# A change to a kernel

A Trainium2 kernel in Tile for eight cores. Each change is traced through the code before it is run; then its result is given, and at the end why.

## The inputs

From the reference program:

~~~python
kernel_name = 'mk_adj_preln_d2_adj_r2_c40eba'
_drawn_inputs = setup_float32
def setup_float32(seed: int=0):
    np.random.seed(seed)
    _w = jnp.asarray
    def _rec_inputs():
        import jax
        import jax.numpy as jnp
        _gk = jax.random.key(0)
        x = -0.0002037 + 1 * jax.random.normal(jax.random.fold_in(_gk, 1), (5000, 128), jnp.float32)
        _a = jax.random.bernoulli(jax.random.fold_in(_gk, 2), 0.0032, (5000, 5000))
        _af = _a.astype(jnp.float32)
        adj = _af
        return (x, adj)
    x, adj = _rec_inputs()
    def _L0_gnn_setup():
        import jax, jax.numpy as jnp
        import numpy as np
        N = 5000
        F = 128
        C = 16
        AL = 0.1
        EPS = 1e-12
        key = jax.random.key(0)
        k1, k2, k3, k4 = jax.random.split(key, 4)
        A = (jax.random.uniform(k1, (N, N)) > 0.99).astype(jnp.float32)
        x = jax.random.normal(k2, (N, F), dtype=jnp.float32)
        h0 = jax.random.normal(k3, (N, F), dtype=jnp.float32)
        labels = jax.random.randint(k4, (N,), 0, C)
        y = jax.nn.one_hot(labels, C, dtype=jnp.float32)
        return {'input': x, 'A': A, 'h0': h0, 'y': y}
    _L0_gnn_all = _L0_gnn_setup()
    _L0_gnn_in = {k: v for k, v in _L0_gnn_all.items() if k in ('h0', 'y')}
    del _L0_gnn_all
    def _L1_gnn_setup():
        import jax, jax.numpy as jnp
        import numpy as np
        N = 4096
        D = 128
        ALPHA = 0.2
        NEG_INF = -9000000000000000.0
        key = jax.random.key(0)
        k1, k2, k3, k4, k5, k6 = jax.random.split(key, 6)
        inputs = jax.random.normal(k1, (N, D), dtype=jnp.float32)
        adj = (jax.random.uniform(k2, (N, N)) < 32.0 / N).astype(jnp.float32)
        adj = jnp.maximum(adj, jnp.eye(N, dtype=jnp.float32))
        cmt_weight = jax.random.uniform(k3, (N, 1), dtype=jnp.float32)
        W = jax.random.normal(k4, (D, D), dtype=jnp.float32) * (1.0 / np.sqrt(D))
        a1 = jax.random.normal(k5, (D, 1), dtype=jnp.float32) * 0.1
        a2 = jax.random.normal(k6, (D, 1), dtype=jnp.float32) * 0.1
        return {'inputs': inputs, 'adj': adj, 'cmt_weight': cmt_weight, 'W': W, 'a1': a1, 'a2': a2}
    _L1_gnn_all = _L1_gnn_setup()
    _L1_gnn_in = {k: v for k, v in _L1_gnn_all.items() if k in ('cmt_weight', 'W', 'a1', 'a2')}
    del _L1_gnn_all
    return {'x': x, 'adj': adj, 'L0_gnn_h0': _L0_gnn_in['h0'], 'L0_gnn_y': _L0_gnn_in['y'], 'L1_gnn_cmt_weight': _L1_gnn_in['cmt_weight'], 'L1_gnn_W': _L1_gnn_in['W'], 'L1_gnn_a1': _L1_gnn_in['a1'], 'L1_gnn_a2': _L1_gnn_in['a2']}
def setup_float32(seed=0):
    import zlib
    import numpy as np
    out = dict(_drawn_inputs(seed))
    spreads = {}
    factors = {'L1_gnn_a1': 3.676}
    for name, (base, spread) in spreads.items():
        noise = np.random.default_rng([zlib.crc32(name.encode()), seed]).standard_normal(out[name].shape)
        drawn = base * np.exp(spread * noise) if base else spread * noise
        out[name] = jnp.asarray(drawn.astype(out[name].dtype))
    for name, factor in factors.items():
        out[name] = (out[name] * factor).astype(out[name].dtype)
    return out
def setup_inputs():
    return {k: jnp.asarray(v).astype(jnp.bfloat16) for k, v in setup_float32(0).items()}
~~~

## The kernel

This version passes the check below.

~~~python
import math
from contextlib import ExitStack
import concourse.bass as bass
from concourse import mybir
from concourse.masks import make_identity
AF = mybir.ActivationFunctionType
ALU = mybir.AluOpType
AX = mybir.AxisListType
BF = mybir.dt.bfloat16
F32 = mybir.dt.float32
U16 = mybir.dt.uint16
ET = mybir.EngineType
N, D, C = 5000, 128, 16
NT, NB, P = 40, 5, 128
NR = 8
OWN = NB * P
LAST = N - OWN
JL = NT - NB
DUP = NT * P - N
PW = 136
HW_ = PW // 2
F0 = 40.0
RMAX = math.exp(0.8 * F0)
FSAFE = 39.0
EPS = 1e-5
TINY = 1e-30
RW = 64
E1 = 3
def input_shard_spec():
    return {}
def kernel(tc, ins, outs):
    nc = tc.nc
    V, S, G, T = nc.vector, nc.scalar, nc.gpsimd, nc.tensor
    x, adj, h0, y = ins["x"], ins["adj"], ins["L0_gnn_h0"], ins["L0_gnn_y"]
    W, a1, a2 = ins["L1_gnn_W"], ins["L1_gnn_a1"], ins["L1_gnn_a2"]
    out = outs[0]
    pid = nc.partition_id()
    base = nc.s_assert_within(pid * OWN - (pid // 7) * DUP, 0, LAST,
                              skip_runtime_bounds_check_because="4480 - 120 is the largest value, at pid 7")
    def rows(t):
        return t[bass.ds(base, OWN), :].rearrange("(b p) f -> p b f", p=P)
    with (
        tc.sbuf_pool(name="cst", bufs=1) as cst,
        tc.sbuf_pool(name="big", bufs=1) as big,
        tc.sbuf_pool(name="sml", bufs=2) as sml,
        tc.tile_pool(name="drm", bufs=1, space=bass.MemoryType.DRAM) as drm,
        tc.psum_pool(name="pst", bufs=1) as pst,
        ExitStack() as late,
        ExitStack() as early,
    ):
        xs = big.tile([P, NB, D], BF, name="xs")
        hown = cst.tile([P, NB, D], BF, name="hown")
        at = big.tile([P, NB, NT, P], BF, name="at")
        ph1 = early.enter_context(tc.sbuf_pool(name="ph1", bufs=1))
        h = ph1.tile([P, NT, D], BF, name="h")
        yt = cst.tile([P, NT, 32], BF, name="yt")
        wn = cst.tile([P, D], BF, name="wn")
        av = cst.tile([P, 2], BF, name="av")
        h0s = cst.tile([P, NB, D], BF, name="h0s")
        V.memset(yt[:], 0.0)
        nc.sync.dma_start(out=xs[:], in_=rows(x))
        nc.scalar.dma_start(out=yt[:, 0:JL, 0:C], in_=y[0:LAST + DUP, :].rearrange("(t p) c -> p t c", p=P))
        nc.scalar.dma_start(out=yt[:, JL:NT, 0:C], in_=y[LAST:N, :].rearrange("(t p) c -> p t c", p=P))
        G.dma_start(out=wn[:], in_=W[:, :])
        G.dma_start(out=av[:, 0:1], in_=a2[:, :])
        G.dma_start(out=av[:, 1:2], in_=a1[:, :])
        S.preload_act_table_set("natural_log_exp_and_others")
        def load_at(b):
            for lo, hi, c in ((0, JL, 0), (JL, NT, LAST)):
                nc.sync.dma_start_transpose(out=at[:, b, lo:hi, :], in_=adj[bass.ds(base + b * P, P), c:c + (hi - lo) * P])
        load_at(0)
        nc.sync.dma_start(out=h0s[:], in_=rows(h0))
        ident = cst.tile([P, P], BF, name="ident")
        tn = cst.tile([P, P], BF, name="tn")
        V.memset(tn[:], TINY * N / P)
        onesb = cst.tile([P, P], BF, name="onesb")
        V.memset(onesb[:], 1.0)
        epst = cst.tile([P, 1], F32, name="epst")
        V.memset(epst[:], EPS)
        lnc = cst.tile([P, 2], F32, name="lnc")
        V.memset(lnc[:, 0:1], math.log(0.8))
        V.memset(lnc[:, 1:2], math.log(0.2))
        negone = cst.tile([P, 1], F32, name="negone")
        V.memset(negone[:], -1.0)
        val = cst.tile([P, NT], BF, name="val")
        V.memset(val[:], 1.0)
        V.memset(val[0:DUP, JL:JL + 1], 0.0)
        vdup = cst.tile([P, RW], BF, name="vdup")
        V.memset(vdup[:], 1.0)
        V.memset(vdup[0:DUP, :], 0.0)
        vown = cst.tile([P, NB], F32, name="vown")
        V.tensor_copy(out=vown[:], in_=val[:, bass.ds(pid * NB, NB)])
        y4 = cst.tile([P, 10, P], BF, name="y4")
        own4 = cst.tile([P, NB, P], BF, name="own4")
        wcat = cst.tile([P, D + 2], BF, name="wcat")
        xh = cst.tile([P, NB, D], F32, name="xh")
        x1 = cst.tile([P, NB, D], F32, name="x1")
        x1p = cst.tile([P, NB, D], F32, name="x1p")
        x1d = drm.tile([NB * P, D], F32, name="x1d")
        payf = [cst.tile([P, n, HW_], F32, name=f"payf{k}") for k, n in enumerate((E1, NB - E1))]
        every = [big.tile([P, NR, n, HW_], F32, name=f"every{k}") for k, n in enumerate((E1, NB - E1))]
        for t in payf:
            V.memset(t[:], 0.0)
        rrow = cst.tile([P, NB, P], BF, name="rrow")
        safe = cst.tile([1, 1], mybir.dt.int32, name="safe")
        fin = [cst.tile([P, n, D], BF, name=f"fin{k}") for k, n in enumerate((3, 2))]
        free = at[:].rearrange("p b t i -> p (b t i)")
        gath = [free[:, 0:3072].rearrange("p (r b f) -> p r b f", r=NR, f=D),
                free[:, 3072:5120].rearrange("p (r b f) -> p r b f", r=NR, f=D)]
        gv = free[:, 5120:11520].rearrange("p (k n) -> p k n", n=NB * P)
        xwv = free[:, 11520:19200].rearrange("p (k n) -> p k n", n=NB * P)
        rlv = free[:, 19200:25600].rearrange("p (k n) -> p k n", n=NB * P)
        mk = big.tile([P, NT, NB, P], BF, name="mk")
        with tc.psum_pool(name="psA", bufs=1) as psA, tc.psum_pool(name="psS", bufs=1) as psS:
            def y_prep():
                for q0, q1 in ((0, 8), (8, 10)):
                    tp = psA.tile([P, 8, P], BF, name="acc", bufs=2)
                    for q in range(q0, q1):
                        T.transpose(tp[:, q - q0, :], yt[:, 4 * q:4 * q + 4, :].rearrange("p a c -> p (a c)"), ident[:])
                    S.activation(out=y4[:, q0:q1, :], in_=tp[:, 0:q1 - q0, :], func=AF.Copy)
                yown = cst.tile([P, NB, 4, 32], BF, name="yown")
                V.tensor_copy(out=yown[:], in_=yt[:, bass.ds(pid * NB, NB), None, :].to_broadcast([P, NB, 4, 32]))
                tp = psA.tile([P, 8, P], BF, name="acc", bufs=2)
                for b in range(NB):
                    T.transpose(tp[:, b, :], yown[:, b, :, :].rearrange("p a c -> p (a c)"), ident[:])
                S.activation(out=own4[:], in_=tp[:, 0:NB, :], func=AF.Copy)
            def w_prep():
                tp = psA.tile([P, 8, P], BF, name="acc", bufs=2)
                T.transpose(tp[:, 0, :], wn[:], ident[:])
                wt = cst.tile([P, P], BF, name="wt")
                V.tensor_copy(out=wt[:], in_=tp[:, 0, :])
                tpf = psA.tile([P, 2], F32, name="acc", bufs=2)
                T.matmul(tpf[:], lhsT=wt[:], rhs=av[:], start=True, stop=True)
                V.tensor_copy(out=wcat[:, 0:D], in_=wn[:])
                V.tensor_copy(out=wcat[:, D:D + 2], in_=tpf[:])
                T.matmul(tpf[0:1, 0:1], lhsT=wcat[:, D:D + 1], rhs=wcat[:, D:D + 1], start=True, stop=True)
                V.tensor_scalar(out=safe[:], in0=tpf[0:1, 0:1], scalar1=FSAFE * FSAFE / D, scalar2=None, op0=ALU.is_le)
            def warm(n):
                wm = psA.tile([P, D], F32, name="acc", bufs=2)
                for _ in range(n):
                    T.matmul(wm[:], lhsT=ident[:], rhs=onesb[:], start=True, stop=True)
            def ln_own():
                st = sml.tile([P, NB, 6], F32, name="st")
                for t in range(NB):
                    V.bn_stats(out=st[:, t, :], in_=xs[:, t, :])
                mv = sml.tile([P, 4, NB], F32, name="mv")
                s, d, m2, _ = (mv[:, k, :] for k in range(4))
                V.tensor_tensor(out=d, in0=st[:, :, 1], in1=st[:, :, 4], op=ALU.subtract)
                V.tensor_tensor(out=m2, in0=st[:, :, 2], in1=st[:, :, 5], op=ALU.add)
                V.tensor_tensor(out=s, in0=st[:, :, 1], in1=st[:, :, 4], op=ALU.add)
                V.tensor_tensor(out=d, in0=d, in1=d, op=ALU.mult)
                V.scalar_tensor_tensor(out=m2, in0=d, scalar=32.0, in1=m2, op0=ALU.mult, op1=ALU.add)
                rs = sml.tile([P, NB], F32, name="rs")
                S.activation(out=rs[:], in_=m2, func=AF.Ln, scale=1.0 / D, bias=epst[:])
                S.activation(out=rs[:], in_=rs[:], func=AF.Exp, scale=-0.5)
                V.tensor_tensor(out=rs[:], in0=rs[:], in1=vown[:], op=ALU.mult)
                nmr = sml.tile([P, NB], F32, name="nmr")
                V.scalar_tensor_tensor(out=nmr[:], in0=s, scalar=-0.5, in1=rs[:], op0=ALU.mult, op1=ALU.mult)
                for t in range(NB):
                    if t < 3:
                        V.tensor_scalar(out=hown[:, t, :], in0=xs[:, t, :], scalar1=rs[:, t:t + 1],
                                        scalar2=nmr[:, t:t + 1], op0=ALU.mult, op1=ALU.add)
                    else:
                        S.activation(out=hown[:, t, :], in_=xs[:, t, :], func=AF.Relu,
                                     scale=rs[:, t:t + 1], bias=nmr[:, t:t + 1])
                V.tensor_scalar(out=hown[:, 0:3, :], in0=hown[:, 0:3, :], scalar1=0.0, scalar2=None, op0=ALU.max)
            LAG = 4
            THIRDS = ((0, 3, 6), (3, 6, 18), (6, 10, 32))
            tiles = {}
            ct = pst.tile([P, 3, 136], F32, name="ct")
            rsums = psA.tile([P, 8, RW], F32, name="rsums")
            def scores(b, t, mid=lambda: None):
                q0, q1, _ = THIRDS[t]
                ss = ph1.tile([P, 16, P], BF, name="ss", bufs=LAG + 2)
                ab = ph1.tile([P, 16, P], BF, name="ab", bufs=LAG)
                tiles[b, t] = ss, ab
                sp = [psS.tile([P, 4, P], F32, name=f"sp{g}") for g in range(4)]
                def half(gs):
                    for q in range(q0, q1):
                        for g in gs:
                            T.matmul(sp[g][:, q - q0, :], lhsT=y4[32 * g:32 * g + 32, q, :],
                                     rhs=own4[32 * g:32 * g + 32, b, :], start=True, stop=True,
                                     tile_position=(32 * g, 0))
                    for g in gs:
                        S.activation(out=ss[:, g:4 * (q1 - q0):4, :], in_=sp[g][:, 0:q1 - q0, :], func=AF.Copy)
                half((0, 1))
                mid()
                half((2, 3))
            def share(b, t):
                q0, q1, p0 = THIRDS[t]
                return q0, q1, p0 + 4 * (b == NB - 1 and t == 2)
            def mult(b, t):
                q0, q1, p0 = share(b, t)
                ss, ab = tiles[b, t]
                n, k = 4 * (q1 - q0), p0 - 4 * q0
                G.tensor_tensor(out=ss[:, k:n, :], in0=ss[:, k:n, :], in1=at[:, b, p0:4 * q1, :], op=ALU.mult)
                V.tensor_tensor(out=ss[:, 0:k, :], in0=ss[:, 0:k, :], in1=at[:, b, 4 * q0:p0, :], op=ALU.mult)
            def absol(b, t):
                q0, q1, _ = THIRDS[t]
                ss, ab = tiles[b, t]
                n = 4 * (q1 - q0)
                V.tensor_scalar(out=ab[:, 0:n, :].bitcast(U16), in0=ss[:, 0:n, :].bitcast(U16),
                                scalar1=0x7FFF, scalar2=None, op0=ALU.bitwise_and)
            def prod(b, t):
                q0, q1, _ = THIRDS[t]
                ss, ab = tiles[b, t]
                if t == 0:
                    tiles[b] = psA.tile([P, D], F32, name="acc", bufs=2), rsums[:, b, :]
                for j in range(4 * q0, 4 * q1):
                    T.matmul(tiles[b][0][:], lhsT=ss[:, j - 4 * q0, :], rhs=h[:, j, :], start=(j == 0), stop=(j == NT - 1))
            def rowsum(b, t):
                q0, q1, _ = THIRDS[t]
                ss, ab = tiles[b, t]
                for j in range(4 * q0, 4 * q1):
                    T.matmul(tiles[b][1], lhsT=ab[:, j - 4 * q0, :], rhs=vdup[:] if j == JL else onesb[:, 0:RW], start=(j == 0), stop=(j == NT - 1))
            def chain(b):
                acc, rsum = tiles[b]
                ri = sml.tile([P, 1], F32, name="ri")
                st = sml.tile([P, 6], F32, name="st2")
                mv = sml.tile([P, 2], F32, name="mv2")
                rs = sml.tile([P, 1], F32, name="rs2")
                rs8 = sml.tile([P, 2], F32, name="rs8")
                ln = sml.tile([P, 1], F32, name="ln")
                rsb = sml.tile([P, 1], BF, name="rsb")
                z = sml.tile([P, D], BF, name="z")
                zt = sml.tile([P, P], BF, name="zt")
                r = sml.tile([P, 1], F32, name="r")
                dd = sml.tile([P, 1], F32, name="dd")
                dg = sml.tile([P, P], BF, name="dg")
                pk, bb = (0, b) if b < E1 else (1, b - E1)
                pay = payf[pk][:].bitcast(BF)
                pf = payf[pk][:, bb, D // 2 + 1:D // 2 + 4]
                held = {}
                def bank():
                    if not held:
                        cb = ct[:, b, :] if b < 3 else psS.tile([P, 512], F32, name=f"sp{b - 3}")
                        held.update(cb=cb, wp=cb[:, 0:D + 2])
                    return held["cb"], held["wp"]
                def s0():
                    V.tensor_scalar(out=ri[:], in0=rsum[:, 0:1], scalar1=1e-12, scalar2=1.0 / 0.9, op0=ALU.max, op1=ALU.mult)
                def s1():
                    V.reciprocal(out=ri[:], in_=ri[:])
                def s2():
                    V.scalar_tensor_tensor(out=x1[:, b, :], in0=acc[:], scalar=ri[:], in1=xh[:, b, :],
                                           op0=ALU.mult, op1=ALU.add)
                    nc.sync.dma_start(out=x1d[b * P:(b + 1) * P, :], in_=x1[:, b, :])
                def s3():
                    V.bn_stats(out=st[:], in_=x1[:, b, :])
                def s4():
                    V.bn_aggr(out=mv[:], in_=st[:])
                def s4a():
                    S.activation(out=ln[:], in_=mv[:, 1:2], func=AF.Ln, bias=epst[:])
                    S.activation(out=rs[:], in_=ln[:], func=AF.Exp, scale=-0.5)
                    S.activation(out=rs8[:, 0:1], in_=ln[:], func=AF.Exp, scale=-0.5, bias=lnc[:, 0:1])
                    S.activation(out=rs8[:, 1:2], in_=ln[:], func=AF.Exp, scale=-0.5, bias=lnc[:, 1:2])
                    if b > 0:
                        S.activation(out=rsb[:], in_=ln[:], func=AF.Exp, scale=-0.5)
                def s5():
                    V.tensor_scalar(out=z[:], in0=x1[:, b, :], scalar1=mv[:, 0:1], scalar2=0.0, op0=ALU.subtract, op1=ALU.max)
                def s5a():
                    if b == 0:
                        V.tensor_tensor(out=rsb[:], in0=rs[:], in1=vown[:, b:b + 1], op=ALU.mult)
                        V.tensor_tensor(out=rs[:], in0=rs[:], in1=vown[:, b:b + 1], op=ALU.mult)
                def s6():
                    cb, wp = bank()
                    T.transpose(cb[:, 0:P // 2].bitcast(BF), z[:], ident[:])
                def s6a():
                    cb, wp = bank()
                    V.tensor_copy(out=zt[:], in_=cb[:, 0:P // 2].bitcast(BF))
                def s7():
                    cb, wp = bank()
                    T.matmul(wp, lhsT=zt[:], rhs=wcat[:], start=True, stop=True)
                    T.matmul(cb[:, D + 2:D + 3], lhsT=z[:], rhs=rsb[:], start=True, stop=True)
                def s7b():
                    cb, wp = bank()
                    S.activation(out=dd[:], in_=wp[:, D:D + 1], func=AF.Exp, scale=rs8[:, 1:2])
                    S.activation(out=r[:], in_=wp[:, D + 1:D + 2], func=AF.Exp, scale=rs8[:, 0:1])
                    S.activation(out=pf[:, 1:2], in_=wp[:, D:D + 1], func=AF.Exp, scale=rs8[:, 0:1])
                    S.activation(out=pf[:, 0:1], in_=wp[:, D:D + 1], func=AF.Copy, scale=rs[:])
                    S.activation(out=pf[:, 2:3], in_=cb[:, D + 2:D + 3], func=AF.Copy)
                    if b > 0:
                        S.activation(out=pay[:, bb, D:D + 1], in_=dd[:], func=AF.Copy)
                def s7a():
                    cb, wp = bank()
                    V.tensor_scalar(out=pay[:, bb, 0:D], in0=wp[:, 0:D], scalar1=rs[:], scalar2=dd[:], op0=ALU.mult, op1=ALU.mult)
                    if b == 0:
                        V.tensor_scalar(out=pay[:, bb, D:D + 1], in0=dd[:], scalar1=vown[:, b:b + 1], scalar2=None, op0=ALU.mult)
                def s8():
                    V.tensor_scalar(out=r[:], in0=r[:], scalar1=RMAX, scalar2=None, op0=ALU.min)
                    V.tensor_scalar(out=dg[:], in0=ident[:], scalar1=r[:], scalar2=None, op0=ALU.mult)
                def s9():
                    cb, wp = bank()
                    T.matmul(cb[:, 0:P], lhsT=onesb[:], rhs=dg[:], start=True, stop=True)
                def s9a():
                    cb, wp = bank()
                    S.activation(out=rrow[:, b, :], in_=cb[:, 0:P], func=AF.Copy)
                return {(1, "v"): s0, (1, "a"): s1, (1, "b"): s2, (1, "c"): s3, (2, "v"): s4, (2, "a"): s5,
                        (3, "m"): s4a, (3, "q"): s6, (3, "c"): s5a, (4, "v"): s6a, (5, "m"): s7, (5, "e"): s7b,
                        (6, "v"): s7a, (6, "a"): s8, (7, "q"): s9, (8, "m"): s9a}
            live = []
            def slot(i, name):
                for i0, c in live:
                    if (i - i0, name) in c:
                        c[i - i0, name]()
            def mask(b, t):
                lo, hi = 4 * THIRDS[t][0], 4 * THIRDS[t][1]
                V.tensor_scalar(out=mk[:, lo:hi, b, :], in0=at[:, b, lo:hi, :], scalar1=0.0, scalar2=None, op0=ALU.is_gt)
            def gprep(b, eng):
                eng.tensor_tensor(out=gv[:, 0:NR, b * P:(b + 1) * P], in0=mk[:, 4::NB, b, :],
                                  in1=rrow[:, b, None, :].to_broadcast([P, NR, P]), op=ALU.mult)
                eng.tensor_tensor(out=gv[:, NR:NR + 2, b * P:(b + 1) * P], in0=mk[:, 3 * NB + 2::4 * NB, b, :],
                                  in1=rrow[:, b, None, :].to_broadcast([P, 2, P]), op=ALU.mult)
            with tc.manual_schedule(engines={ET.PE, ET.Activation, ET.DVE, ET.Pool}):
                make_identity(nc, ident[:])
                ln_own()
                y_prep()
                w_prep()
                with tc.collective(replica_groups=[list(range(8))], shared_outs=[h[:]], sems=1) as ch:
                    ch.remote_dma_broadcast_einops(h[:].rearrange("p (r b) f -> p r b f", r=NR), hown[:],
                                                   remote_sem=ch.sems[0], repeat="R p b f -> S p R b f")
                    ch.wait_inc(ch.sems[0], 16, acquire=[h[:]])
                for b in range(1, NB):
                    load_at(b)
                order = [(b, t) for b in range(NB) for t in range(3)]
                def send(k):
                    cc.remote_dma_broadcast_einops(every[k][:], payf[k][:], remote_sem=cc.sems[k], repeat="R p b f -> S p R b f")
                last = len(order)
                LATE_MASKS = {14: (3, 0), 15: (3, 1), 16: (3, 2), 20: (4, 0), 21: (4, 1), 22: (4, 2)}
                made = 0
                for i in range(last + LAG + 9):
                    lag = LAG if i < 8 else 3 if i < 11 else 2 if i < last else 1
                    done = []
                    while made < min(i - lag + 1, last):
                        done.append(order[made])
                        made += 1
                    def mid():
                        slot(i, "m")
                        for d in done:
                            prod(*d)
                    if i < last:
                        scores(*order[i], mid=mid)
                        for d in done:
                            rowsum(*d)
                    else:
                        for d in done:
                            prod(*d)
                        if not done:
                            slot(i, "m")
                    if i == 3:
                        V.scalar_tensor_tensor(out=xh[:], in0=h0s[:], scalar=0.1, in1=xs[:], op0=ALU.mult, op1=ALU.add)
                    slot(i, "p")
                    slot(i, "v")
                    slot(i, "e")
                    if 1 <= i < last + 1:
                        absol(*order[i - 1])
                    if i >= last and done:
                        for d in done:
                            rowsum(*d)
                        slot(i, "m")
                    slot(i, "a")
                    if i < last:
                        mult(*order[i])
                    slot(i, "b")
                    if 1 <= i < last + 1 and order[i - 1][0] < 3:
                        mask(*order[i - 1])
                    slot(i, "c")
                    live += [(i, chain(b)) for b, t in done if t == 2]
                    slot(i, "q")
                    if i == last:
                        cc = late.enter_context(tc.collective(
                            replica_groups=[list(range(8))], shared_outs=[t[:] for t in every] + gath, sems=4))
                    if i == 17:
                        send(0)
                    if i == 16:
                        gprep(0, G)
                    if i == 17:
                        gprep(1, G)
                    if i == 20:
                        gprep(2, G)
                    if i == 22:
                        send(1)
                    if i in LATE_MASKS:
                        mask(*LATE_MASKS[i])
                    if i == 23:
                        gprep(3, V)
                gprep(4, V)
            nc.sync.dma_start(out=x1p[:], in_=x1d[:].rearrange("(p b) f -> p b f", b=NB))
        with tc.psum_pool(name="ps2", bufs=1, reuse_waits="tile") as ps2:
            for k in range(2):
                cc.wait_inc(cc.sems[k], 16, acquire=[every[k][:]])
            accs = ps2.tile([P, NB, 512], F32, name="accs")
            started = set()
            def gather_rows(w, r, k, t):
                for b in range(NB):
                    T.matmul(accs[:, b, 0:D + 1], lhsT=w[:, b::NB], rhs=every[k][:].bitcast(BF)[:, r, t, 0:D + 1],
                             start=(b not in started), stop=False)
                    started.add(b)
            rr = rrow[:].rearrange("p b i -> p (b i)")
            nx = nr = 0
            for k, n in enumerate((E1, NB - E1)):
                for r in range(NR):
                    for t in range(n):
                        jt = r * NB + k * E1 + t
                        mj = mk[:, jt, :, :].rearrange("p b i -> p (b i)")
                        e = every[k][:, r, t, D // 2 + 2:D // 2 + 3]
                        if k * E1 + t == 4 or (k * E1 + t == 2 and r in (3, 7)):
                            g = gv[:, r if k else NR + r // 4, :]
                            w = rlv[:, nr, :]
                            nr += 1
                            S.activation(out=w, in_=g, func=AF.Relu, scale=e, bias=negone[:])
                            gather_rows(mj, r, k, t)
                        else:
                            w = xwv[:, nx % 12, :]
                            nx += 1
                            V.tensor_scalar(out=w, in0=rr, scalar1=e, scalar2=1.0, op0=ALU.mult, op1=ALU.max)
                            eng = G if k * E1 + t == 1 or (k and r in (1, 4, 6)) else V
                            eng.tensor_tensor(out=w, in0=w, in1=mj, op=ALU.mult)
                        gather_rows(w, r, k, t)
            ut = cst.tile([P, 2], F32, name="ut")
            for k in range(2):
                V.tensor_reduce(out=ut[:, k:k + 1], in_=every[k][:, :, :, D // 2 + 3], axis=AX.XY, op=ALU.add)
            V.tensor_tensor(out=ut[:, 0:1], in0=ut[:, 0:1], in1=ut[:, 1:2], op=ALU.add)
            utb = cst.tile([P, P], BF, name="utb")
            V.tensor_scalar(out=utb[:], in0=onesb[:], scalar1=ut[:, 0:1], scalar2=TINY, op0=ALU.mult, op1=ALU.mult)
            for b in range(NB):
                T.matmul(accs[:, b, 0:D], lhsT=utb[:], rhs=wn[:], start=False, stop=False)
                T.matmul(accs[:, b, D:D + 1], lhsT=tn[:], rhs=onesb[:, 0:1], start=False, stop=True)
            rd = cst.tile([P, NB], F32, name="rd")
            for k, (b0, b1) in enumerate(((0, 3), (3, 5))):
                V.reciprocal(out=rd[:, b0:b1], in_=accs[:, b0:b1, D])
                nu = sml.tile([P, 3, D], F32, name="nu")
                for b in range(b0, b1):
                    S.activation(out=nu[:, b - b0, :], in_=accs[:, b, 0:D], func=AF.Relu, scale=rd[:, b:b + 1])
                V.tensor_tensor(out=fin[k][:], in0=nu[:, 0:b1 - b0, :], in1=x1p[:, b0:b1, :], op=ALU.add)
                cc.remote_dma_broadcast_einops(gath[k], fin[k][:], remote_sem=cc.sems[2 + k], repeat="R p b f -> S p R b f")
            for k, (b0, b1) in enumerate(((0, 3), (3, 5))):
                cc.wait_inc(cc.sems[2 + k], 16, acquire=[gath[k]])
                nb = b1 - b0
                eng = (nc.sync, nc.scalar)[k]
                eng.dma_start(out=out[0:7 * 640, :].rearrange("(r p b) f -> p r b f", r=7, b=NB)[:, :, b0:b1, :],
                              in_=gath[k][:, 0:7, :, :])
                eng.dma_start(out=out[LAST + DUP:N, :].rearrange("(p b) f -> p b f", b=NB)[:, b0:b1, :],
                              in_=gath[k][DUP // NB:P, 7, :, :])
        late.close()
        early.close()
        ok = nc.values_load(safe[0:1, 0:1], min_val=0, max_val=1)
        with tc.If(ok == 0):
            guarded(tc, nc, base, adj, out, x1, wcat, ident, epst, free, mk[:].rearrange("p t b i -> p (t b i)"))
def guarded(tc, nc, base, adj, out, x1, wcat, ident, epst, m1, m2):
    V, S, G, T = nc.vector, nc.scalar, nc.gpsimd, nc.tensor
    with (
        tc.sbuf_pool(name="gs", bufs=1) as gs,
        tc.sbuf_pool(name="gt", bufs=2) as gt,
        tc.psum_pool(name="gp", bufs=1) as gp,
    ):
        own = gs.tile([P, NB, HW_], F32, name="own")
        alls = gs.tile([P, NR, NB, HW_], F32, name="alls")
        res = gs.tile([P, NB, D], BF, name="res")
        allr = m1[:, 20160:25280].rearrange("p (r b f) -> p r b f", r=NR, f=D)
        f1 = gs.tile([P, NB], F32, name="f1")
        idf = gs.tile([P, P], F32, name="idf")
        V.tensor_copy(out=idf[:], in_=ident[:])
        onesf = gs.tile([P, P], F32, name="onesf")
        V.memset(onesf[:], 1.0)
        V.memset(own[:], 0.0)
        for b in range(NB):
            st = gt.tile([P, 6], F32, name="gst")
            V.bn_stats(out=st[:], in_=x1[:, b, :])
            mv = gt.tile([P, 2], F32, name="gmv")
            V.bn_aggr(out=mv[:], in_=st[:])
            rs = gt.tile([P, 1], F32, name="grs")
            S.activation(out=rs[:], in_=mv[:, 1:2], func=AF.Ln, bias=epst[:])
            S.activation(out=rs[:], in_=rs[:], func=AF.Exp, scale=-0.5)
            z = gt.tile([P, D], F32, name="gz")
            V.tensor_scalar(out=z[:], in0=x1[:, b, :], scalar1=mv[:, 0:1], scalar2=rs[:], op0=ALU.subtract, op1=ALU.mult)
            zb = gt.tile([P, D], BF, name="gzb")
            V.tensor_scalar(out=zb[:], in0=z[:], scalar1=0.0, scalar2=None, op0=ALU.max)
            tp = gp.tile([P, P], BF, name="gtp")
            T.transpose(tp[:], zb[:], ident[:])
            zt = gt.tile([P, P], BF, name="gzt")
            V.tensor_copy(out=zt[:], in_=tp[:])
            wp = gp.tile([P, D + 2], F32, name="gwp")
            T.matmul(wp[:], lhsT=zt[:], rhs=wcat[:], start=True, stop=True)
            V.tensor_copy(out=own[:].bitcast(BF)[:, b, 0:D], in_=wp[:, 0:D])
            V.tensor_copy(out=own[:, b, D // 2 + 1:D // 2 + 2], in_=wp[:, D:D + 1])
            V.tensor_copy(out=f1[:, b:b + 1], in_=wp[:, D + 1:D + 2])
        inc = nc.gpsimd.remote_dma_broadcast_local_sem_inc
        with tc.collective(replica_groups=[list(range(8))], shared_outs=[alls[:], allr], sems=4) as c:
            c.remote_dma_broadcast_einops(alls[:], own[:], remote_sem=c.sems[0], local_sem=c.sems[1],
                                          repeat="R p b f -> S p R b f")
            c.wait_inc(c.sems[1], inc, acquire_for_writing=[own[:]], block_collective=True)
            c.wait_inc(c.sems[0], 16, acquire=[alls[:]])
            f2 = m1[:, 5120:5120 + 2 * N].bitcast(F32)
            for jt in range(NT):
                dg = gt.tile([P, P], F32, name="gdg")
                V.tensor_scalar(out=dg[:], in0=idf[:], scalar1=alls[:, jt // NB, jt % NB, D // 2 + 1:D // 2 + 2],
                                scalar2=None, op0=ALU.mult)
                fp = gp.tile([P, P], F32, name="gfp")
                T.matmul(fp[:], lhsT=onesf[:], rhs=dg[:], start=True, stop=True)
                lo = jt * P if jt < JL else LAST + (jt - JL) * P
                S.activation(out=f2[:, lo:lo + P], in_=fp[:], func=AF.Copy)
            e = m2[:, 0:2 * N].bitcast(F32)
            am = m2[:, 2 * N:4 * N].bitcast(F32)
            an = m1[:, 15120:15120 + N]
            wf = m2[:, 4 * N:4 * N + NT * P]
            w = wf.rearrange("p (t i) -> p t i", i=P)
            V.memset(w, 0.0)
            for b in range(NB):
                nc.sync.dma_start(out=an, in_=adj[bass.ds(base + b * P, P), :])
                V.tensor_scalar(out=e, in0=f2, scalar1=f1[:, b:b + 1], scalar2=None, op0=ALU.add)
                V.scalar_tensor_tensor(out=e, in0=e, scalar=0.2, in1=e, op0=ALU.mult, op1=ALU.max)
                V.tensor_scalar(out=am, in0=an, scalar1=0.0, scalar2=None, op0=ALU.is_gt)
                V.tensor_tensor(out=e, in0=e, in1=am, op=ALU.mult)
                V.tensor_scalar(out=am, in0=am, scalar1=1.0, scalar2=9e15, op0=ALU.subtract, op1=ALU.mult)
                V.tensor_tensor(out=e, in0=e, in1=am, op=ALU.add)
                m = gt.tile([P, 1], F32, name="gm")
                V.tensor_reduce(out=m[:], in_=e, axis=AX.X, op=ALU.max)
                V.tensor_scalar(out=m[:], in0=m[:], scalar1=-1.0, scalar2=None, op0=ALU.mult)
                sums = gt.tile([P, 2], F32, name="gsum")
                S.activation(out=wf[:, 0:JL * P], in_=e[:, 0:JL * P], func=AF.Exp, bias=m[:],
                             accum_out=sums[:, 0:1])
                S.activation(out=wf[:, JL * P + DUP:NT * P], in_=e[:, JL * P:N], func=AF.Exp, bias=m[:],
                             accum_out=sums[:, 1:2])
                V.tensor_tensor(out=sums[:, 0:1], in0=sums[:, 0:1], in1=sums[:, 1:2], op=ALU.add)
                V.reciprocal(out=sums[:, 0:1], in_=sums[:, 0:1])
                acc = gp.tile([P, D], F32, name="gacc")
                for q in range(0, NT, 8):
                    tp = gp.tile([P, 8, P], BF, name="gtp8")
                    for k in range(8):
                        T.transpose(tp[:, k, :], w[:, q + k, :], ident[:])
                    wt = gt.tile([P, 8, P], BF, name="gwt")
                    V.tensor_copy(out=wt[:], in_=tp[:])
                    for k in range(8):
                        jt = q + k
                        T.matmul(acc[:], lhsT=wt[:, k, :], rhs=alls[:].bitcast(BF)[:, jt // NB, jt % NB, 0:D],
                                 start=(jt == 0), stop=(jt == NT - 1))
                nu = gt.tile([P, D], F32, name="gnu")
                S.activation(out=nu[:], in_=acc[:], func=AF.Relu, scale=sums[:, 0:1])
                V.tensor_tensor(out=res[:, b, :], in0=nu[:], in1=x1[:, b, :], op=ALU.add)
            c.remote_dma_broadcast_einops(allr, res[:], remote_sem=c.sems[2], local_sem=c.sems[3],
                                          repeat="R p b f -> S p R b f")
            c.wait_inc(c.sems[3], inc, acquire_for_writing=[res[:]], block_collective=True)
            c.wait_inc(c.sems[2], 16, acquire=[allr])
        nc.sync.dma_start(out=out[0:7 * 640, :].rearrange("(r b p) f -> p r b f", r=7, b=NB), in_=allr[:, 0:7, :, :])
        nc.sync.dma_start(out=out[LAST + P:N, :].rearrange("(b p) f -> p b f", p=P), in_=allr[:, 7, 1:NB, :])
        nc.sync.dma_start(out=out[LAST + DUP:LAST + P, :], in_=allr[DUP:P, 7, 0, :])
~~~

## The check

Each version is built for the chip and then run in the instruction-level simulator with its race detector on. The run must end, and the outputs must be finite and agree with the reference within bounds. A version can fail by a data race, a semaphore race, a deadlock, NaN or inf, wrong values, a read of memory that it has not written, or a refusal by the build. The simulator fills memory that was never written with NaN and refuses most reads of bytes that still belong to an earlier tile. Tile gives a tile its slot at its first write; tiles of one tag take their slots in the order in which the code first writes them, while other ready work may be reordered; a deadlock over slots is found when the kernel is built. The race detector takes semaphore waits and drains, with what follows from them, as order. Queue order serves between TensorE's matmuls and transposes, except in the row-tile case below; on another engine it does not order a compute instruction's write after an earlier compute instruction's read, whatever the distance. It also counts as data races, when nothing orders them, two engines on one PSUM bank and 32-partition quadrant, reads included; two matmuls from different row tiles of one tiling mode into one bank and quadrant; and two Pool instructions in which different Q7 cores both read or both write the same 16 partitions, the cores being counted from each operand's start partition. A wait on an engine's compute instruction covers its earlier compute instructions. Most reads of SBUF or PSUM bytes last written under another tensor's name are refused, padding included.

## Change 1, to the kernel above

~~~diff
--- before.py
+++ after.py
@@ -59,8 +59,8 @@
         h0s = cst.tile([P, NB, D], BF, name="h0s")
         V.memset(yt[:], 0.0)
         nc.sync.dma_start(out=xs[:], in_=rows(x))
-        nc.scalar.dma_start(out=yt[:, 0:JL, 0:C], in_=y[0:LAST + DUP, :].rearrange("(t p) c -> p t c", p=P))
-        nc.scalar.dma_start(out=yt[:, JL:NT, 0:C], in_=y[LAST:N, :].rearrange("(t p) c -> p t c", p=P))
+        nc.sync.dma_start(out=yt[:, 0:JL, 0:C], in_=y[0:LAST + DUP, :].rearrange("(t p) c -> p t c", p=P))
+        nc.sync.dma_start(out=yt[:, JL:NT, 0:C], in_=y[LAST:N, :].rearrange("(t p) c -> p t c", p=P))
         G.dma_start(out=wn[:], in_=W[:, :])
         G.dma_start(out=av[:, 0:1], in_=a2[:, :])
         G.dma_start(out=av[:, 1:2], in_=a1[:, :])
@@ -68,7 +68,10 @@
         def load_at(b):
             for lo, hi, c in ((0, JL, 0), (JL, NT, LAST)):
                 nc.sync.dma_start_transpose(out=at[:, b, lo:hi, :], in_=adj[bass.ds(base + b * P, P), c:c + (hi - lo) * P])
-        load_at(0)
+        mk = big.tile([P, NT, NB, P], BF, name="mk")
+        an = mk[:].rearrange("p t b i -> p (t b i)")[:, NT * OWN - N:NT * OWN]
+        for lo, hi in ((0, 2048), (2048, N)):
+            nc.sync.dma_start(out=an[:, lo:hi], in_=adj[bass.ds(base, P), lo:hi])
         nc.sync.dma_start(out=h0s[:], in_=rows(h0))
         ident = cst.tile([P, P], BF, name="ident")
         tn = cst.tile([P, P], BF, name="tn")
@@ -110,7 +113,6 @@
         gv = free[:, 5120:11520].rearrange("p (k n) -> p k n", n=NB * P)
         xwv = free[:, 11520:19200].rearrange("p (k n) -> p k n", n=NB * P)
         rlv = free[:, 19200:25600].rearrange("p (k n) -> p k n", n=NB * P)
-        mk = big.tile([P, NT, NB, P], BF, name="mk")
         with tc.psum_pool(name="psA", bufs=1) as psA, tc.psum_pool(name="psS", bufs=1) as psS:
             def y_prep():
                 for q0, q1 in ((0, 8), (8, 10)):
@@ -135,6 +137,16 @@
                 V.tensor_copy(out=wcat[:, D:D + 2], in_=tpf[:])
                 T.matmul(tpf[0:1, 0:1], lhsT=wcat[:, D:D + 1], rhs=wcat[:, D:D + 1], start=True, stop=True)
                 V.tensor_scalar(out=safe[:], in0=tpf[0:1, 0:1], scalar1=FSAFE * FSAFE / D, scalar2=None, op0=ALU.is_le)
+            def a_prep(q):
+                tp = psA.tile([P, 8, P], BF, name="acc", bufs=2)
+                for k in range(8):
+                    j = 8 * q + k
+                    c = j * P if j < JL else LAST + (j - JL) * P
+                    T.transpose(tp[:, k, :], an[:, c:c + P], ident[:])
+                if q in (1, 3):
+                    S.activation(out=at[:, 0, 8 * q:8 * q + 8, :], in_=tp[:], func=AF.Copy)
+                else:
+                    V.tensor_copy(out=at[:, 0, 8 * q:8 * q + 8, :], in_=tp[:])
             def warm(n):
                 wm = psA.tile([P, D], F32, name="acc", bufs=2)
                 for _ in range(n):
@@ -164,14 +176,14 @@
                         S.activation(out=hown[:, t, :], in_=xs[:, t, :], func=AF.Relu,
                                      scale=rs[:, t:t + 1], bias=nmr[:, t:t + 1])
                 V.tensor_scalar(out=hown[:, 0:3, :], in0=hown[:, 0:3, :], scalar1=0.0, scalar2=None, op0=ALU.max)
-            LAG = 4
+            LAG = 3
             THIRDS = ((0, 3, 6), (3, 6, 18), (6, 10, 32))
             tiles = {}
             ct = pst.tile([P, 3, 136], F32, name="ct")
             rsums = psA.tile([P, 8, RW], F32, name="rsums")
             def scores(b, t, mid=lambda: None):
                 q0, q1, _ = THIRDS[t]
-                ss = ph1.tile([P, 16, P], BF, name="ss", bufs=LAG + 2)
+                ss = ph1.tile([P, 16, P], BF, name="ss", bufs=LAG + 3)
                 ab = ph1.tile([P, 16, P], BF, name="ab", bufs=LAG)
                 tiles[b, t] = ss, ab
                 sp = [psS.tile([P, 4, P], F32, name=f"sp{g}") for g in range(4)]
@@ -212,7 +224,7 @@
                 q0, q1, _ = THIRDS[t]
                 ss, ab = tiles[b, t]
                 for j in range(4 * q0, 4 * q1):
-                    T.matmul(tiles[b][1], lhsT=ab[:, j - 4 * q0, :], rhs=vdup[:] if j == JL else onesb[:, 0:RW], start=(j == 0), stop=(j == NT - 1))
+                    T.matmul(rsums[:, b, :], lhsT=ab[:, j - 4 * q0, :], rhs=vdup[:] if j == JL else onesb[:, 0:RW], start=(j == 0), stop=(j == NT - 1))
             def chain(b):
                 acc, rsum = tiles[b]
                 ri = sml.tile([P, 1], F32, name="ri")
@@ -315,6 +327,8 @@
                 ln_own()
                 y_prep()
                 w_prep()
+                for q in range(5):
+                    a_prep(q)
                 with tc.collective(replica_groups=[list(range(8))], shared_outs=[h[:]], sems=1) as ch:
                     ch.remote_dma_broadcast_einops(h[:].rearrange("p (r b) f -> p r b f", r=NR), hown[:],
                                                    remote_sem=ch.sems[0], repeat="R p b f -> S p R b f")
@@ -328,7 +342,7 @@
                 LATE_MASKS = {14: (3, 0), 15: (3, 1), 16: (3, 2), 20: (4, 0), 21: (4, 1), 22: (4, 2)}
                 made = 0
                 for i in range(last + LAG + 9):
-                    lag = LAG if i < 8 else 3 if i < 11 else 2 if i < last else 1
+                    lag = LAG if i < 10 else 2 if i < last else 1
                     done = []
                     while made < min(i - lag + 1, last):
                         done.append(order[made])
@@ -339,8 +353,8 @@
                             prod(*d)
                     if i < last:
                         scores(*order[i], mid=mid)
-                        for d in done:
-                            rowsum(*d)
+                        if i > 1:
+                            rowsum(*order[i - 2])
                     else:
                         for d in done:
                             prod(*d)
@@ -353,9 +367,9 @@
                     slot(i, "e")
                     if 1 <= i < last + 1:
                         absol(*order[i - 1])
-                    if i >= last and done:
-                        for d in done:
-                            rowsum(*d)
+                    if i == last:
+                        rowsum(*order[i - 2])
+                        rowsum(*order[i - 1])
                         slot(i, "m")
                     slot(i, "a")
                     if i < last:
~~~

### Trace

**Step 1. The hunks.**
- The two `yt` loads go from the scalar queue to the sync queue.
- `mk` is declared earlier. `an` is a view of its last 5000 elements per partition, and two plain loads into `an` replace `load_at(0)`.
- The old `mk` declaration goes.
- New `a_prep(q)`: PE transposes `an` into tag `acc` (psA, 2 bufs), and ACT or DVE copies to `at[:, 0]`.
- `LAG` 4 to 3; `ss` bufs `LAG + 3` = 6 as before; `ab` bufs 4 to 3.
- `rowsum` writes `rsums[:, b, :]` directly.
- `a_prep(0..4)` is called before the collective.
- The lag schedule becomes 3 for i<10, 2 for i<15, then 1.
- `rowsum` runs on `order[i - 2]` instead of on `done`, with the last two at `i == last`.

**Step 2. The `yt` loads.** `V.memset(yt[:], 0.0)` precedes them in the code, and the loads overlap its bytes, so Tile makes them wait for it. Columns C..31 keep the memset zeros. Only the issuing queue differs.

**Step 3. `an`: extent and indices.** `NT * OWN` = 40·640 = 25600, so `an` is elements 20600..25599, 5000 wide. Loads 0:2048 and 2048:5000 cover it all. The byte offset 41200 is element aligned. In `a_prep`, j=0 reads columns 0..127; j=34 reads 4352..4479; j=35 gives c=4360; j=39 gives 4872..4999. All are written, under `mk`'s name. Columns 4360..4479 are read twice, as the two ranges of `load_at` do with c=0 and c=LAST.

**Step 4. Orientation and values.** `an` has rows on partitions. The transpose puts the column on the partition and row i on the free axis, the layout `dma_start_transpose` gave `at[:, b, t, :]`. q=0..4 with 8 tiles each fills all 40. Values are 0/1 in bf16, hence exact. `tp` is bf16 like the input, and every pair is contiguous and aligned, the form in which the Trainium skill's PSUM page says each transposed element lands at its own address.

**Step 5. Does mask data collide with `an` in `mk`?** The tail begins at 20600/640, so jt = 32..39. `mask(0, 0)` at i=1 writes jt 0..11, and `mask(0, 2)` at i=3 writes jt 24..39, hitting the tail. By then all five `a_prep` calls are earlier in program order; the write on DVE after the PE read of the same tensor is a dependency Tile turns into a semaphore. Later, every (t, b) block of `mk` is written by 15 masks before `gather_rows`, so no adjacency value survives as mask. Closed.

**Step 6. Views taken before the first write.** `free = at[:]...` now precedes any write of `at`. Does this matter? The view is symbolic; `gath`, `gv` and the rest are used only after the phase-1 writes. `at[:, 0]` is elements 0..5119, exactly the `gath` bytes, whose collective is entered at i=15, after `mult` and the masks of b=0. Closed.

**Step 7. PSUM slots of `acc`.** Sequence: y_prep 3, w_prep 2, a_prep 5, then one per b. Each tile is one 2 KiB bank. The q=2 transposes need q=0's DVE copy, which needs only q=0's transposes. On ACT the order is y_prep's copies, then q=1 and q=3; on DVE, the `wcat`/`safe` work, then q=0, 2, 4. Each engine's list follows program order, so no cycle appears. Prod tiles: acc(0) at i=3 needs q=3's copy, acc(1) at i=6 needs q=4's. acc(2) is taken by order[6] at i=9, and acc(0)'s last reader `s2` is at i=6. acc(3): order[9] at i=11, acc(1) read at i=9. acc(4): order[12] at i=14, acc(2) read at i=11.

**Step 8. Lag by hand.** i=3: order[0]. i=5: order[2], chain(0). i=8: order[5], chain(1). i=9: order[6]. i=10: limit 9, so orders 7 and 8, chain(2). i=11: 9. i=13: 11, chain(3). i=14: 12. i=15: limit 15, so 13 and 14, chain(4). No item is skipped.

**Step 9. Rowsum coverage.** i=2..14 gives orders 0..12; i=15 gives 13 and 14. `absol(order[k])` is written at i=k+1, and rowsum of it at k+2; for order 14 both are at i=15, absol first. Accumulation over j is in order for each b, and b's group ends before b+1's `start=True`, so clearing the bank's bits in `rsums` loses no partial sum. rowsum(b,2) falls at i=4, 7, 10, 13, 15 against chain starts 5, 8, 10, 13, 15; `s0` reads one iteration after the start, so the sum is complete. `tiles[b]` is still set by `prod(b, 0)` before `chain(b)`.

**Step 10. `rsums` as one bank.** DVE reads `rsums[:, 0, 0:1]` at i=6 while PE has b=1's group open. It is a single tensor, and Tile serializes same-bank accesses of two engines within it. rowsum at i=6 is earlier in the code than `s0`, the next at i=7 is later; no cycle.

**Step 11. `ab` with 3 slots, `ss` with 6.** absol(k) at k+1 needs slot k−3, last read by rowsum at k−1. For k=14: slot of 11, rowsum at i=13. `ss`(i) needs prod(i−6), issued by i−3 at the latest; its absol was at i−5. Neither can wait on later work.

**Step 12. Chains now offset differently.** Starts 5, 8, 10, 13, 15 replace 6, 8, 11, 13, 15. Do `sml` tags with 2 bufs hold? Chain 2 against chain 0: `z` written i=12, last read i=10; `rs2` written i=13, read until i=11; `dg` written i=16, read i=12. Chain 4 against 2: `z` i=17 against 15; `rs2` i=18 against 16; `dg` i=21 against 17. They hold.

At i=16, `s9a` of chain 1 (ACT) and `s7a` of chain 2 (DVE) both read `ct`, one bank. That would be a bank race if unordered, but `ct` is one tile and the same serialization covers reads. Each `ct` matmul is a lone start/stop group, so cleared bits do no harm.

**Step 13. Consumers of the chains.** `xh` is made at i=3; `s2` of chain 0 is at i=6. `send(0)` at i=17 needs `s7a` of chain 2, now i=16. `gprep(0..2)` at 16, 17, 20 need `s9a` at 13, 16, 18. Chains 3 and 4 are unmoved, their `sp0`/`sp1` tiles following scores of i=14. `slot(i, "m")` at i=15 still runs exactly once.

**Step 14. Transposes and the collective.** Removing `load_at(0)` removes DMA transposes before the h exchange; the remaining ones are issued after it. The first use of `h` moves to i=3. PE then waits for the broadcast, which depends on `hown` from `ln_own`, not on prod. No circular wait.

**Step 15. Weighing.** No ordering, indexing or slot fault was found; SBUF shrinks by one `ab` slot. The riskiest new access is the adjacency staged in `mk`'s tail and later overwritten by `mask(0, 2)`; it closes on `a_prep` reading through the same tile, in program order before the mask. The forecast is a pass, with remaining doubt on the tighter sharing of the `ct` bank.

Verdict before the run: it passes the check (chance of passing: 88 in 100).

### Result

The version read memory that it had not written, or went out of bounds.

~~~text
concourse.bass_interp.WorkerFailure: Worker process crashed during simulation: 1 (exit code 1), 2 (exit code 1), 3 (exit code 1), 4 (exit code 1), 5 (exit code 1), 6 (exit code 1), 7 (exit code 1), 8 (exit code 1)
Worker 1 raised RuntimeError: Attempt to read data for psum tensor ct_181 (id: 1) accessed memory that's uninitialized
(The other workers' errors are in this exception's `raised`, and on stderr.)
~~~

## Trying a fix

The message names `ct`, the tile from which `bank()` serves chains 0 to 2, and a read of memory never written. The new lag schedule takes orders 7 and 8 at i=10, so chain 2 starts at 10 instead of 11. Its `s7`, keyed (5, "m"), and `s7b`, keyed (5, "e"), therefore both fall at i=15, which is `last`. There `done` holds orders 13 and 14, so `if not done` skips the early `slot(i, "m")`; the "m" slot comes only after the rowsums, behind `slot(i, "e")`. `s7b` thus reads `wp[:, D:D + 1]`, column 128 of `ct[:, 2, :]`, before `s7` writes it; the transpose filled only columns 0 to 63. The old starts put no "m" stage at 15. Step 13 counted that slot but not its place. The repair is to run "m" once, before "v" and "e"; moving it there keeps the new schedule.

~~~diff
--- before.py
+++ after.py
@@ -359,6 +359,5 @@
                         for d in done:
                             prod(*d)
-                        if not done:
-                            slot(i, "m")
+                        slot(i, "m")
                     if i == 3:
                         V.scalar_tensor_tensor(out=xh[:], in0=h0s[:], scalar=0.1, in1=xs[:], op0=ALU.mult, op1=ALU.add)
@@ -371,5 +370,4 @@
                         rowsum(*order[i - 2])
                         rowsum(*order[i - 1])
-                        slot(i, "m")
                     slot(i, "a")
                     if i < last:
~~~

At i=15 `s7` of chain 2 now precedes `s7b`, and its inputs exist: `rsb` from i=13 and `zt` from i=14. No other stage falls in that "m" slot, and later iterations still run it once, before "v". The rowsums of orders 13 and 14 stay behind `absol`, ahead of `s0` at i=16. The remaining risk is a second fault hidden by this early stop, in the shared `ct` bank or the staged adjacency; the recount of slots shows none, so a pass is likely. Chance of passing: 88 in 100.

The patched version passed the check.

The pass confirms that issuing `s7` before `s7b` at i=15 removes the reported read, and no second fault showed; the patched version was not run on a chip. It cures the order and keeps all of the change; at i=15 it moves the two matmuls of `s7` ahead of the two last rowsums on PE and adds none. Placing `slot(i, "m")` above the `prod` loop of the same branch would also serve. The two hunks were only tested together.

## Why change 1 failed

The rule is that the code must issue a write before the read that needs it, in program order. Here the placement of the slots in the loop body decides that order. Tile makes a write issued after a read wait for that read, so no wait that it adds can supply the data. Before the change the late slot was empty at i=15, which protected these lines.

A chip would be harmed: the code itself places the read first, and the Trainium skill's PSUM page says that nothing resets PSUM data within a process, so the read returns what was left there and `dd`, `r` and the payload scalars of block 2 would be wrong (not run).

The trace in hindsight. Step 13 fell short: "`slot(i, "m")` at i=15 still runs exactly once." The count is right, but its place in the iteration was not examined. Steps 8 and 12 had chain 2 starting at 10, so offset 5 lands on 15. The dictionary entries and the loop text showed the reversal before any run.

Step 12 checked `sml` slot reuse and the sharing of the `ct` bank for the shifted chains, not producer before consumer inside one iteration. It places chain 2's last `z` read at 15, which is `s7` itself, without asking what else ran at 15.

Step 15's "No ordering, indexing or slot fault was found" falls with this. Its remaining doubt named the `ct` bank, but for sharing, not for a missing write. The patched version passed with the lags, rowsum iterations and the `acc`, `ab` and `ss` slots as the trace counted them.

To carry over. When a change shifts the start of a staged chain in a hand-ordered loop, recompute which steps land on the boundary iteration. There, check in that iteration's own slot order that each producer is issued before its consumer.
